# A change to a kernel

A Trainium2 kernel in raw Bass for eight cores. Each change is traced through the code before it is run; then its result is given, and at the end why.

## The inputs

From the reference program:

~~~python
kernel_name = 'mk_adj_resnorm_d1_adj_r2_4d41e1'
_drawn_inputs = setup_inputs
def setup_inputs(seed: int=0):
    np.random.seed(seed)
    _w = jnp.asarray
    def _rec_inputs():
        import jax
        import jax.numpy as jnp
        _gk = jax.random.key(seed)
        x = -0.003407 + 1.001 * jax.random.normal(jax.random.fold_in(_gk, 1), (64, 128, 64), jnp.float32)
        _w = (1.0 + jnp.arange(128, dtype=jnp.float32)) ** (-0.5)
        _w = _w / _w.mean()
        _pij = jnp.clip(0.125 * _w[:, None] * _w[None, :], 0.0, 1.0)
        _a = jax.random.uniform(jax.random.fold_in(_gk, 2), (64, 128, 128)) < _pij
        _a = jnp.logical_or(_a, jnp.swapaxes(_a, -1, -2))
        _a = jnp.logical_or(_a, jnp.eye(128, dtype=bool))
        _af = _a.astype(jnp.float32)
        _af = _af * jax.random.uniform(jax.random.fold_in(_gk, 3), (64, 128, 128), jnp.float32, 0.05, 0.999994)
        adj = _af
        return (x, adj)
    x, adj = _rec_inputs()
    def _L0_gnn_setup():
        import jax, jax.numpy as jnp
        import numpy as np
        B, N, F_IN, H = (4, 256, 64, 128)
        key = jax.random.key(seed)
        ks = jax.random.split(key, 14)
        s = lambda fan_in: 1.0 / np.sqrt(fan_in)
        inp = {'x': jax.random.normal(ks[0], (B, N, F_IN), dtype=jnp.float32), 'adj': jax.random.uniform(ks[1], (B, N, N), dtype=jnp.float32), 'skip_conn': 0, 'W_e1': jax.random.uniform(ks[2], (2 * F_IN, H), minval=-s(2 * F_IN), maxval=s(2 * F_IN)), 'b_e1': jax.random.uniform(ks[3], (H,), minval=-s(2 * F_IN), maxval=s(2 * F_IN)), 'W_e2': jax.random.uniform(ks[4], (H, H), minval=-s(H), maxval=s(H)), 'b_e2': jax.random.uniform(ks[5], (H,), minval=-s(H), maxval=s(H)), 'W_n1': jax.random.uniform(ks[6], (H, H), minval=-s(H), maxval=s(H)), 'b_n1': jax.random.uniform(ks[7], (H,), minval=-s(H), maxval=s(H)), 'W_n2': jax.random.uniform(ks[8], (H, H), minval=-s(H), maxval=s(H)), 'b_n2': jax.random.uniform(ks[9], (H,), minval=-s(H), maxval=s(H)), 'W_out': jax.random.uniform(ks[10], (F_IN + H, F_IN), minval=-s(F_IN + H), maxval=s(F_IN + H)), 'b_out': jax.random.uniform(ks[11], (F_IN + H,), minval=-s(F_IN + H), maxval=s(F_IN + H))[:F_IN]}
        return inp
    _L0_gnn_all = _L0_gnn_setup()
    _L0_gnn_in = {k: v for k, v in _L0_gnn_all.items() if k in ('W_e1', 'b_e1', 'W_e2', 'b_e2', 'W_n1', 'b_n1', 'W_n2', 'b_n2', 'W_out', 'b_out')}
    del _L0_gnn_all
    return {'x': x, 'adj': adj, 'L0_gnn_W_e1': _L0_gnn_in['W_e1'], 'L0_gnn_b_e1': _L0_gnn_in['b_e1'], 'L0_gnn_W_e2': _L0_gnn_in['W_e2'], 'L0_gnn_b_e2': _L0_gnn_in['b_e2'], 'L0_gnn_W_n1': _L0_gnn_in['W_n1'], 'L0_gnn_b_n1': _L0_gnn_in['b_n1'], 'L0_gnn_W_n2': _L0_gnn_in['W_n2'], 'L0_gnn_b_n2': _L0_gnn_in['b_n2'], 'L0_gnn_W_out': _L0_gnn_in['W_out'], 'L0_gnn_b_out': _L0_gnn_in['b_out']}
def setup_inputs(seed=0):
    import zlib
    import numpy as np
    out = dict(_drawn_inputs(seed))
    spreads = {}
    factors = {'L0_gnn_b_e1': 4.353, 'L0_gnn_b_n1': 8.0, 'L0_gnn_b_n2': 3.846}
    for name, (base, spread) in spreads.items():
        noise = np.random.default_rng([zlib.crc32(name.encode()), seed]).standard_normal(out[name].shape)
        drawn = base * np.exp(spread * noise) if base else spread * noise
        out[name] = jnp.asarray(drawn.astype(out[name].dtype))
    for name, factor in factors.items():
        out[name] = (out[name] * factor).astype(out[name].dtype)
    return out
~~~

## The kernel

This version passes the check below.

~~~python
from contextlib import ExitStack
import concourse.bass as bass
from concourse import mybir
ALU = mybir.AluOpType
ACT = mybir.ActivationFunctionType
F32 = mybir.dt.float32
BF16 = mybir.dt.bfloat16
CORES = 8
TJ = 8
BANK = 512
Z_RING = 3
Y_RING = 5
P_RING = 4
A_RING = 12
CHUNK = 2
FIRST_TILES = 8
COUPLES, LATE_COUPLES, END_COUPLES, MORE_FROM, END = 3, 4, 2, 4, 2
POOL_REST = 4
FIRST_Y = 4
DVE_FIRST, ACT_FIRST = (0, 1, 4, 5), (2, 3, 6, 7)
LATE = 2
RELU_LEAD = (3, 4, 5, 6, 7, 7)
WARM_FIRST, WARM_NEXT = 8, 7
DMA = 16
LN_EPS = 1e-5
GROUPS = ((0, 1), (2, 3), (4, 5), (6,), (7,))
PARTS = ((1, 3), (3, 5), (5, 7), (7, 8))
PE_VU, PE_ROWS = (8, 29, 52, 84), 21
ACT_VU, ACT_ROWS = ((0, 4), (1, 7), (3, 3), (5, 3)), (1, 3)
PACK_CHUNK, X_CHUNK, NAT_CHUNK = 9, (11, 21, 36), (16, 32, 48, 56, 60)
ADD_EYE = 15
PE_NODE = (6, 10, 13)
ACT_BIAS, ACT_PREP, ACT_NODE, ACT_ROOT = (0, 6), (2, 1), (3, 5), 6
DVE_NORM = (29, 30, 30, 31, 31)
def build_gnn(nc, x_ones, adj_t, adj_n, adj_first, pack, edge_pack, node_pack, out_pack, out):
    K, B, N = x_ones.shape
    F = K - 1
    H = edge_pack.shape[0]
    TILES = N // TJ
    PAIRS = TILES // 2
    ALL = TILES * B
    CHUNKS = ALL // CHUNK
    HALF = BANK // N
    assert N == 128 and H == 128 and TJ == 2 * HALF and TILES % CHUNK == 0 and FIRST_TILES % CHUNK == 0
    assert sum(GROUPS, ()) == tuple(range(B)) and all(len(g) <= 2 for g in GROUPS)
    with ExitStack() as ctx:
        def sb(name, shape, dt=F32):
            return ctx.enter_context(nc.sbuf_tensor(name, shape, dt))
        def ps(name, shape):
            return ctx.enter_context(nc.psum_tensor(name, shape, F32))
        def sem(name):
            return ctx.enter_context(nc.semaphore(name))
        first_pack = sb("first_pack", [K, 2 * H + N])
        w_v, w_u = first_pack[:, 0:H], first_pack[:, H:2 * H]
        first_x = first_pack[:, 2 * H:2 * H + N]
        edge_sb = sb("edge_sb", [H, H + 1])
        w_e2, b_e2 = edge_sb[:, 0:H], edge_sb[:, H:H + 1]
        node_sb = sb("node_sb", [H, 2 * H + F + 2])
        w_n1, w_n2 = node_sb[:, 0:H], node_sb[:, H:2 * H]
        w_out_h = node_sb[:, 2 * H:2 * H + F]
        b_n1, b_n2 = node_sb[:, 2 * H + F:2 * H + F + 1], node_sb[:, 2 * H + F + 1:2 * H + F + 2]
        out_sb = sb("out_sb", [K, 2 * F])
        w_out_x, eye = out_sb[:, 0:F], out_sb[:, F:2 * F]
        neg_b_e2 = sb("neg_b_e2", [H, 1])
        mean_x = sb("mean_x", [K, 1])
        mean_h = sb("mean_h", [H, 1])
        spare_x = sb("spare_x", [K, F])
        spare_h = sb("spare_h", [H, F])
        x_sb = sb("x_sb", [K, B, N])
        adj_nat = sb("adj_nat", [N, B, N])
        adj_wide = sb("adj_wide", [H, A_RING, CHUNK, TJ, N])
        first_vu = sb("first_vu", [H, 2, N])
        vu = sb("vu", [H, len(PARTS), 2, 2, N])
        b_wide = sb("b_wide", [H, N])
        b_rows = sb("b_rows", [N, H])
        agg = sb("agg", [H, B, N])
        y_ring = sb("y_ring", [H, Y_RING, 2 * TJ, N])
        prod = sb("prod", [H, P_RING, TJ, N])
        node1 = sb("node1", [H, 2 * N])
        node2 = sb("node2", [H, 2 * N])
        squares = sb("squares", [N, 2, F])
        total = sb("total", [N, 2])
        var4 = sb("var4", [N, 2])
        inv2 = sb("inv2", [N, 2])
        std = sb("std", [N, 2])
        rstd = sb("rstd", [N, 2])
        quarter_eps = sb("quarter_eps", [N, 1])
        y_out = sb("y_out", [N, 2, 2, F])
        root_in = sb("root_in", [N, 1])
        zeros = sb("zeros", [H, 2 * N], BF16)
        z_ps = ps("z_ps", [H, Z_RING, TJ, N])
        act_bank = ps("act_bank", [H, BANK])
        first_ps = act_bank[:, 0:2 * N]
        first_sums = act_bank[:, 2 * N:4 * N].rearrange("p (s n) -> p s n", s=2)
        node_bank = ps("node_bank", [H, BANK])
        first_pack_in = sem("first_pack_in")
        edge_pack_in = sem("edge_pack_in")
        node_pack_in = sem("node_pack_in")
        out_pack_in = sem("out_pack_in")
        x_in = [sem(f"x_in_{part}") for part in range(len(PARTS))]
        adj_nat_in = [sem(f"adj_nat_in_{g}") for g in range(len(GROUPS))]
        neg_b_set = sem("neg_b_set")
        x0_in = sem("x0_in")
        root_in_set = sem("root_in_set")
        zeros_set = sem("zeros_set")
        eps_set = sem("eps_set")
        tile_in = [sem(f"tile_in_{t}") for t in range(FIRST_TILES)]
        adj_in = [sem(f"adj_in_{s}") for s in range(A_RING)]
        vu_done = sem("vu_done")
        first_saved = sem("first_saved")
        vu_saved = sem("vu_saved")
        rows_mm = sem("rows_mm")
        rows_saved = sem("rows_saved")
        b_wide_set = sem("b_wide_set")
        first_y_dve = sem("first_y_dve")
        first_y_act = sem("first_y_act")
        y_sum = sem("y_sum")
        y_ready = sem("y_ready")
        z_ready = sem("z_ready")
        z_free = sem("z_free")
        first_summed = sem("first_summed")
        first_saved_of = sem("first_saved_of")
        rest_set = sem("rest_set")
        eye_added = sem("eye_added")
        means_done = sem("means_done")
        out_weights_set = sem("out_weights_set")
        node_mm = sem("node_mm")
        node_act = sem("node_act")
        squared = sem("squared")
        root_done = sem("root_done")
        norm_step = sem("norm_step")
        stored = [sem(f"stored_{s}") for s in range(2)]
        NORM = len(DVE_NORM)
        LAST = len(GROUPS) - 1
        ends = {group[-1] + 1: g for g, group in enumerate(GROUPS)}
        def couples(tile):
            if tile >= ALL - END:
                return END_COUPLES
            return LATE_COUPLES if tile >= ALL - TILES + MORE_FROM else COUPLES
        def paired(tile, n):
            return n % 2 == 0 and n // 2 < couples(tile)
        def pieces(b):
            if b < B - 1:
                return [(0, TILES, COUPLES)]
            return [(0, MORE_FROM, COUPLES), (MORE_FROM, TILES - END, LATE_COUPLES)]
        def of_couples(a, piece, which):
            lo, hi, many = piece
            return a.rearrange("p (t q two) -> p t q two", q=TJ // 2, two=2)[:, lo:hi, 0:many, which]
        def relu_lead(pair):
            return min(RELU_LEAD[pair] if pair < len(RELU_LEAD) else pair + 2, PAIRS * B - 1)
        def z_of(tile):
            return z_ps[:, tile % Z_RING]
        def rows(a):
            return a.rearrange("p j i -> p (j i)")
        def node_ps(g):
            return (act_bank if g == LAST else node_bank)[:, 0:2 * N]
        def dev_ps(g):
            if g == LAST:
                return z_of(ALL)[:, HALF, 0:2 * F]
            return node_bank[:, 2 * N:2 * N + 2 * F]
        def std2(g):
            if g == LAST:
                return z_of(ALL)[:, HALF + 1, 0:2]
            return node_bank[:, 2 * N + 2 * F:2 * N + 2 * F + 2]
        def freed(tile, half):
            return 2 * tile + half + 1
        def v_of(b):
            return vu[:, (b - 1) // 2, 0, (b - 1) % 2, :] if b else first_vu[:, 0, :]
        def u_of(b):
            return vu[:, (b - 1) // 2, 1, (b - 1) % 2, :] if b else first_vu[:, 1, :]
        def flat(a):
            return a.rearrange("p b n -> p (b n)")
        block = ctx.enter_context(nc.Block())
        @block.sync
        def _(sp):
            def first_tile(t):
                dst = adj_wide[:, t // CHUNK, t % CHUNK].rearrange("p j i -> p (j i)")
                sp.dma_start(dst, adj_first[t]).then_inc(tile_in[t], DMA)
            def x_part(part):
                some = slice(*PARTS[part])
                sp.dma_start(x_sb[:, some], x_ones[:, some]).then_inc(x_in[part], DMA)
            def nat_part(g):
                some = slice(GROUPS[g][0], GROUPS[g][-1] + 1)
                sp.dma_start(adj_nat[:, some], adj_n[:, some]).then_inc(adj_nat_in[g], DMA)
            def adj_chunk(c):
                if c >= A_RING:
                    sp.wait_ge(z_free, freed((c - A_RING) * CHUNK + CHUNK - 1, 1))
                b, q = divmod(c, TILES // CHUNK)
                src = adj_t[b, q * CHUNK * TJ:(q + 1) * CHUNK * TJ, :].rearrange("j i -> (j i)")
                sp.dma_start(adj_wide[:, c % A_RING].rearrange("p t j i -> p (t j i)"),
                             src.partition_broadcast(H)).then_inc(adj_in[c % A_RING], DMA)
            def store(g):
                first, size = GROUPS[g][0], len(GROUPS[g])
                sp.wait_ge(norm_step, NORM * (g + 1))
                sp.dma_start(out[first:first + size].rearrange("b n f -> n b f"), y_out[:, g % 2, 0:size, :]
                             ).then_inc(stored[g % 2], DMA)
            sp.dma_start(first_pack[:], pack).then_inc(first_pack_in, DMA)
            sp.dma_start(edge_sb[:], edge_pack).then_inc(edge_pack_in, DMA)
            for t in range(FIRST_TILES):
                first_tile(t)
                if t == 5:
                    sp.dma_start(x_sb[:, 0:1], x_ones[:, 0:1]).then_inc(x0_in, DMA)
                    x_part(0)
            for c in range(FIRST_TILES // CHUNK, CHUNKS):
                adj_chunk(c)
                if c in X_CHUNK:
                    x_part(X_CHUNK.index(c) + 1)
                if c in NAT_CHUNK:
                    nat_part(NAT_CHUNK.index(c))
                if c == PACK_CHUNK:
                    sp.dma_start(node_sb[:], node_pack).then_inc(node_pack_in, DMA)
                    sp.dma_start(out_sb[:], out_pack).then_inc(out_pack_in, DMA)
                if c == 40:
                    store(0)
                if c == 56:
                    store(1)
            for g in range(2, LAST + 1):
                store(g)
            sp.wait_ge(stored[0], DMA * (LAST // 2 + 1))
            sp.wait_ge(stored[1], DMA * ((LAST + 1) // 2))
        @block.gpsimd
        def _(pool):
            def rest(b):
                pool.wait_ge(first_saved_of, b + 1)
                for piece in pieces(b):
                    first, second = of_couples(agg[:, b, :], piece, 0), of_couples(agg[:, b, :], piece, 1)
                    ins = nc.gpsimd.tensor_tensor(second, second, first, ALU.subtract)
                ins.then_inc(rest_set, 1)
            for pair in range(FIRST_Y // 2, PAIRS * B):
                b, p = divmod(pair, PAIRS)
                if pair == FIRST_Y // 2:
                    pool.wait_ge(first_saved, 1)
                if b and p == 0:
                    pool.wait_ge(vu_saved, (b + 1) // 2)
                if pair >= Y_RING:
                    pool.wait_ge(z_ready, 4 * (pair - Y_RING + 1))
                lo, at = max(0, FIRST_Y - 2 * pair) * TJ, p * 2 * TJ
                y = y_ring[:, pair % Y_RING, lo:, :]
                shape = [H, 2 * TJ - lo, N]
                each_v = v_of(b).unsqueeze(1).broadcast_to(shape)
                each_u = u_of(b)[:, at + lo:at + 2 * TJ].unsqueeze(2).broadcast_to(shape)
                nc.gpsimd.tensor_tensor(y, each_v, each_u, ALU.add).then_inc(y_sum, 1)
                if b and p == POOL_REST:
                    rest(b - 1)
                if pair == ADD_EYE:
                    pool.wait_ge(out_pack_in, DMA)
                    nc.gpsimd.tensor_tensor(w_out_x, w_out_x, eye, ALU.add).then_inc(eye_added, 1)
            rest(B - 1)
            pool.wait_ge(first_summed, ALL)
            pool.wait_ge(z_free, freed(ALL - 1, 0))
            piece = (TILES - END, TILES, END_COUPLES)
            first, second = of_couples(agg[:, B - 1, :], piece, 0), of_couples(agg[:, B - 1, :], piece, 1)
            nc.gpsimd.tensor_tensor(second, second, first, ALU.subtract).then_inc(rest_set, 1)
        @block.scalar
        def _(act):
            act.wait_ge(root_in_set, 1)
            nc.scalar.activation(root_in[:], root_in[:], ACT.Sqrt)
            def first_y(tile, nodes):
                for n in nodes:
                    j = tile * TJ + n
                    ins = nc.scalar.activation(y_ring[:, tile // 2, tile % 2 * TJ + n, :], first_vu[:, 0, :],
                                               ACT.Relu, bias=first_vu[:, 1, j:j + 1])
                    if n % HALF == HALF - 1:
                        ins.then_inc(first_y_act, 1)
            def save_vu(part):
                lo, hi = PARTS[part]
                act.wait_ge(vu_done, part + 2)
                src = node_bank[:].rearrange("p (s b n) -> p s b n", s=2, b=2)[:, :, 0:hi - lo, :]
                nc.scalar.activation(vu[:, part, :, 0:hi - lo, :], src, ACT.Copy).then_inc(vu_saved, 1)
            def save_rows():
                act.wait_ge(rows_mm, 1)
                nc.scalar.activation(b_rows[:], node_bank[:, 0:H], ACT.Copy).then_inc(rows_saved, 1)
            def relu_y(pair):
                act.wait_ge(y_sum, pair + 1 - FIRST_Y // 2)
                slot = y_ring[:, pair % Y_RING, max(0, FIRST_Y - 2 * pair) * TJ:, :]
                nc.scalar.activation(slot, slot, ACT.Relu).then_inc(y_ready, 1)
            def sum_firsts(tile):
                b, t = divmod(tile, TILES)
                for n in range(0, 2 * couples(tile), 2):
                    if n % HALF == 0:
                        act.wait_ge(z_free, freed(tile, n // HALF))
                    p = prod[:, tile % P_RING, n, :]
                    to = (agg if tile >= ALL - END else first_sums)[:, b if tile >= ALL - END else b % 2,
                                                                    t * TJ + n:t * TJ + n + 1]
                    ins = nc.scalar.activation(p, p, ACT.Copy, accum_out=to)
                ins.then_inc(first_summed, 1)
            def save_firsts(b):
                act.wait_ge(first_summed, TILES * b + pieces(b)[-1][1])
                for piece in pieces(b):
                    ins = nc.scalar.activation(of_couples(agg[:, b, :], piece, 0),
                                               of_couples(first_sums[:, b % 2, :], piece, 0), ACT.Copy)
                ins.then_inc(first_saved_of, 1)
            def spread_bias():
                act.wait_ge(zeros_set, 1)
                act.wait_ge(edge_pack_in, DMA)
                nc.scalar.activation(b_wide[:], zeros[:, 0:N], ACT.Identity, bias=b_e2).then_inc(b_wide_set, 1)
            def prepare():
                act.wait_ge(node_pack_in, DMA)
                nc.scalar.activation(spare_h[:], w_out_h, ACT.Copy, scale=-1.0 / F, accum_out=mean_h[:]
                                     ).then_inc(means_done, 1)
                act.wait_ge(eye_added, 1)
                nc.scalar.activation(spare_x[:], w_out_x, ACT.Copy, scale=-1.0 / F, accum_out=mean_x[:]
                                     ).then_inc(means_done, 1)
                act.wait_ge(means_done, 2)
                nc.scalar.activation(w_out_h, w_out_h, ACT.Identity, bias=mean_h[:]).then_inc(out_weights_set, 1)
                nc.scalar.activation(w_out_x, w_out_x, ACT.Identity, bias=mean_x[:]).then_inc(out_weights_set, 1)
            def node_relu(g, layer):
                dst, bias = ((node1, b_n1), (node2, b_n2))[layer]
                cols = len(GROUPS[g]) * N
                act.wait_ge(node_mm, 3 * g + layer + 1)
                nc.scalar.activation(dst[:, 0:cols], node_ps(g)[:, 0:cols], ACT.Relu, bias=bias
                                     ).then_inc(node_act, 1)
            def root(g):
                size = len(GROUPS[g])
                act.wait_ge(node_mm, 3 * g + 3)
                if g:
                    act.wait_ge(norm_step, NORM * g)
                for k in range(size):
                    ins = nc.scalar.activation(squares[:, k, :], dev_ps(g)[:, k * F:(k + 1) * F], ACT.Square,
                                               accum_out=total[:, k:k + 1])
                ins.then_inc(squared, 1)
                act.wait_ge(squared, g + 1)
                act.wait_ge(eps_set, 1)
                nc.scalar.activation(std2(g)[:, 0:size], total[:, 0:size], ACT.Sqrt, bias=quarter_eps[:],
                                     scale=0.25 / F).then_inc(root_done, 1)
            act.wait_ge(vu_done, 1)
            nc.scalar.activation(first_vu[:].rearrange("p s n -> p (s n)"), first_ps, ACT.Copy
                                 ).then_inc(first_saved, 1)
            act.wait_ge(first_saved, 1)
            first_y(0, ACT_FIRST)
            first_y(1, ACT_FIRST)
            first_y(2, range(TJ))
            relu_y(FIRST_Y // 2)
            for b in range(B):
                for p in range(PAIRS):
                    pair = PAIRS * b + p
                    for n in range(relu_lead(pair - 1) + 1 if pair else FIRST_Y // 2 + 1, relu_lead(pair) + 1):
                        relu_y(n)
                    if b and p == 0:
                        save_firsts(b - 1)
                    if b in ends and p in ACT_NODE:
                        node_relu(ends[b], ACT_NODE.index(p))
                    if b in ends and p == ACT_ROOT and ends[b] < LAST - 1:
                        root(ends[b])
                    if (b, p) in ACT_VU:
                        save_vu(ACT_VU.index((b, p)))
                    if (b, p) == ACT_ROWS:
                        save_rows()
                    if (b, p) == ACT_BIAS:
                        spread_bias()
                    if (b, p) == ACT_PREP:
                        prepare()
                    for tile in (2 * pair, 2 * pair + 1):
                        if tile == ALL - END:
                            save_firsts(B - 1)
                        sum_firsts(tile)
            node_relu(LAST, 0)
            root(LAST - 1)
            node_relu(LAST, 1)
            root(LAST)
        @block.vector
        def _(dve):
            nc.vector.memset(zeros[:], 0.0).then_inc(zeros_set, 1)
            nc.vector.memset(root_in[:], 1.0).then_inc(root_in_set, 1)
            nc.vector.memset(quarter_eps[:], 0.25 * LN_EPS).then_inc(eps_set, 1)
            dve.wait_ge(first_saved, 1)
            for tile, nodes in ((0, DVE_FIRST), (1, DVE_FIRST), (3, range(TJ))):
                for n in nodes:
                    j = tile * TJ + n
                    ins = nc.vector.tensor_scalar(y_ring[:, tile // 2, tile % 2 * TJ + n, :], first_ps[:, 0:N],
                                                  first_vu[:, 1, j:j + 1], 0.0, ALU.add, ALU.max)
                    if n % HALF == HALF - 1 or n % HALF == 1 and nodes == DVE_FIRST:
                        ins.then_inc(first_y_dve, 1)
            dve.wait_ge(edge_pack_in, DMA)
            nc.vector.tensor_scalar(neg_b_e2[:], b_e2, -1.0, None, ALU.mult).then_inc(neg_b_set, 1)
            dve.wait_ge(neg_b_set, 1)
            def adj_landed(tile):
                c = tile // CHUNK
                if tile < FIRST_TILES:
                    dve.wait_ge(tile_in[tile], DMA)
                elif tile % CHUNK == 0:
                    dve.wait_ge(adj_in[c % A_RING], DMA * (c // A_RING + (c % A_RING >= FIRST_TILES // CHUNK)))
            def adj_of(tile):
                return adj_wide[:, tile // CHUNK % A_RING, tile % CHUNK]
            def edges(tile, half):
                b, t = divmod(tile, TILES)
                dve.wait_ge(z_ready, 2 * tile + half + 1)
                if half == 0 and tile >= P_RING:
                    dve.wait_ge(first_summed, tile - P_RING + 1)
                for n in range(half * HALF, (half + 1) * HALF):
                    if tile == ALL - 1 and n == TJ - LATE:
                        dve.wait_ge(z_ready, 2 * ALL + 1)
                    if n % 2 and paired(tile, n - 1):
                        continue
                    last = n + paired(tile, n)
                    e = z_of(tile)[:, n:last + 1, :]
                    if tile == ALL - 1 and n >= TJ - LATE:
                        e = z_of(ALL)[:, n - TJ + LATE:last + 1 - TJ + LATE, :]
                    ins = nc.vector.scalar_tensor_tensor(
                        out=prod[:, tile % P_RING, n:last + 1, :] if paired(tile, n) else e, in0=e, scalar=neg_b_e2[:],
                        in1=adj_of(tile)[:, n:last + 1, :], op0=ALU.max, op1=ALU.mult,
                        accum_out=agg[:, b, t * TJ + last:t * TJ + last + 1])
                ins.then_inc(z_free, 1)
            def norm(g, step):
                size = len(GROUPS[g])
                if step == 0:
                    dve.wait_ge(squared, g + 1)
                    for k in range(size):
                        ins = nc.vector.tensor_scalar(var4[:, k:k + 1], total[:, k:k + 1], 0.25 / F, 0.25 * LN_EPS,
                                                      ALU.mult, ALU.add)
                if step == 1:
                    dve.wait_ge(root_done, g + 1)
                    ins = nc.vector.reciprocal(inv2[:, 0:size], std2(g)[:, 0:size])
                if step == 2:
                    dve.wait_ge(norm_step, NORM * g + 2)
                    for k in range(size):
                        ins = nc.vector.scalar_tensor_tensor(
                            out=std[:, k:k + 1], in0=var4[:, k:k + 1], scalar=inv2[:, k:k + 1],
                            in1=std2(g)[:, k:k + 1], op0=ALU.mult, op1=ALU.add)
                if step == 3:
                    dve.wait_ge(norm_step, NORM * g + 3)
                    ins = nc.vector.reciprocal(rstd[:, 0:size], std[:, 0:size])
                if step == 4:
                    dve.wait_ge(norm_step, NORM * g + 4)
                    if g >= 2:
                        dve.wait_ge(stored[g % 2], DMA * (g // 2))
                    for k in range(size):
                        ins = nc.vector.tensor_scalar(y_out[:, g % 2, k, :], dev_ps(g)[:, k * F:(k + 1) * F],
                                                      rstd[:, k:k + 1], None, ALU.mult)
                ins.then_inc(norm_step, 1)
            for b in range(B):
                for t in range(TILES):
                    tile = TILES * b + t
                    adj_landed(tile)
                    for half in range(2):
                        edges(tile, half)
                        for step, at in enumerate(DVE_NORM):
                            if b in ends and ends[b] < LAST - 1 and at == 2 * t + half:
                                norm(ends[b], step)
            for g in (LAST - 1, LAST):
                for step in range(NORM):
                    norm(g, step)
        @block.tensor
        def _(pe):
            def first_products():
                pe.wait_ge(first_pack_in, DMA)
                nc.tensor.matmul(first_ps[:, 0:N], w_v, first_x, start=True, stop=True)
                nc.tensor.matmul(first_ps[:, N:2 * N], w_u, first_x, start=True, stop=True).then_inc(vu_done, 1)
            def vu_products(part):
                lo, hi = PARTS[part]
                pe.wait_ge(x_in[part], DMA)
                if part == 1:
                    pe.wait_ge(rows_saved, 1)
                if part > 1:
                    pe.wait_ge(norm_step, NORM * (part - 1))
                for side, w in enumerate((w_v, w_u)):
                    ins = nc.tensor.matmul(node_bank[:, side * 2 * N:(side * 2 + hi - lo) * N], w,
                                           flat(x_sb[:, lo:hi]), start=True, stop=True)
                ins.then_inc(vu_done, 1)
            def bias_rows():
                pe.wait_ge(vu_saved, 1)
                pe.wait_ge(node_pack_in, DMA)
                pe.wait_ge(b_wide_set, 1)
                nc.tensor.matmul(node_bank[:, 0:H], b_wide[:], w_n1, start=True, stop=True).then_inc(rows_mm, 1)
            def z_half(tile, half):
                pair = tile // 2
                if tile < FIRST_Y:
                    if tile != 2:
                        pe.wait_ge(first_y_dve, 2 * min(tile, 2) + half + 1)
                    if tile != 3:
                        pe.wait_ge(first_y_act, 2 * tile + half + 1)
                elif half == 0 and tile % 2 == 0:
                    pe.wait_ge(y_ready, pair + 1 - FIRST_Y // 2)
                if tile >= Z_RING:
                    pe.wait_ge(z_free, freed(tile - Z_RING, half))
                at = tile % 2 * TJ + half * HALF
                y = y_ring[:, pair % Y_RING, at:at + HALF, :]
                z = z_of(tile)[:, half * HALF:(half + 1) * HALF, :]
                if tile < ALL - 1 or half == 0:
                    nc.tensor.matmul(rows(z), w_e2, rows(y), start=True, stop=True).then_inc(z_ready, 1)
                else:
                    early = HALF - LATE
                    nc.tensor.matmul(rows(z[:, 0:early]), w_e2, rows(y[:, 0:early]), start=True, stop=True
                                     ).then_inc(z_ready, 1)
                    pe.wait_ge(z_free, freed(ALL - Z_RING, 0))
                    nc.tensor.matmul(rows(z_of(ALL)[:, 0:LATE]), w_e2, rows(y[:, early:]), start=True, stop=True
                                     ).then_inc(z_ready, 1)
            def out_x_product(g, k, b):
                nc.tensor.matmul(dev_ps(g)[:, k * F:(k + 1) * F], x_sb[:, b, :], w_out_x, start=True, stop=False)
            def node_product(g, layer):
                first, size = GROUPS[g][0], len(GROUPS[g])
                cols = size * N
                if layer == 0:
                    pe.wait_ge(adj_nat_in[g], DMA)
                    if g == 0:
                        pe.wait_ge(x0_in, DMA)
                    if g < LAST:
                        pe.wait_ge(vu_saved, min(g + 2, len(PARTS)))
                    if g == 0:
                        pe.wait_ge(node_pack_in, DMA)
                    elif g < LAST:
                        pe.wait_ge(norm_step, NORM * g)
                    else:
                        pe.wait_ge(z_free, freed(ALL - Z_RING, 1))
                        for k, b in enumerate(GROUPS[g]):
                            out_x_product(g, k, b)
                        pe.wait_ge(first_saved_of, B)
                    nc.tensor.matmul(node_ps(g)[:, 0:cols], b_rows[:], flat(adj_nat[:, first:first + size]), start=True,
                                     stop=False)
                    pe.wait_ge(z_free, freed(TILES * (GROUPS[g][-1] + 1) - 1, 1))
                    pe.wait_ge(rest_set, GROUPS[g][-1] + 1 + (g == LAST))
                    nc.tensor.matmul(node_ps(g)[:, 0:cols], w_n1, flat(agg[:, first:first + size]), start=False,
                                     stop=True).then_inc(node_mm, 1)
                if layer == 1:
                    pe.wait_ge(node_act, 2 * g + 1)
                    nc.tensor.matmul(node_ps(g)[:, 0:cols], w_n2, node1[:, 0:cols], start=True, stop=True
                                     ).then_inc(node_mm, 1)
                if layer == 2:
                    if g == 0:
                        pe.wait_ge(out_weights_set, 2)
                    pe.wait_ge(node_act, 2 * g + 2)
                    for k, b in enumerate(GROUPS[g]):
                        if g < LAST:
                            out_x_product(g, k, b)
                        mm = nc.tensor.matmul(dev_ps(g)[:, k * F:(k + 1) * F], node2[:, k * N:(k + 1) * N], w_out_h, start=False, stop=True)
                    mm.then_inc(node_mm, 1)
            def keep_busy(times):
                for _ in range(times):
                    nc.tensor.matmul(rows(z_ps[:, 0, 0:2, :]), zeros[:, 0:H], zeros[:], start=True, stop=True)
            pe.wait_ge(zeros_set, 1)
            keep_busy(WARM_FIRST)
            first_products()
            keep_busy(WARM_NEXT)
            pe.wait_ge(edge_pack_in, DMA)
            for b in range(B):
                for t in range(TILES):
                    tile = TILES * b + t
                    for half in range(2):
                        z_half(tile, half)
                    if tile in PE_VU:
                        vu_products(PE_VU.index(tile))
                    if tile == PE_ROWS:
                        bias_rows()
                    if b in ends and t in PE_NODE:
                        node_product(ends[b], PE_NODE.index(t))
            for layer in range(3):
                node_product(LAST, layer)
def kernel(x, adj, L0_gnn_W_e1, L0_gnn_b_e1, L0_gnn_W_e2, L0_gnn_b_e2, L0_gnn_W_n1, L0_gnn_b_n1,
           L0_gnn_W_n2, L0_gnn_b_n2, L0_gnn_W_out, L0_gnn_b_out):
    import numpy as np
    import concourse.bacc as bacc
    from concourse.bass_utils import run_bass_kernel_spmd
    def laid(a):
        return np.ascontiguousarray(a)
    def column(a):
        return laid(np.asarray(a).reshape(-1, 1))
    def row(a):
        return laid(np.asarray(a).reshape(1, -1))
    x, adj = np.asarray(x), np.asarray(adj)
    features, hidden = x.shape[2], np.asarray(L0_gnn_W_e2).shape[0]
    x_t, adj_t, adj_n = x.transpose(2, 0, 1), adj.transpose(0, 2, 1), adj.transpose(1, 0, 2)
    x_ones = np.concatenate([x_t, np.ones((1,) + x_t.shape[1:], x.dtype)])
    w_e1 = np.asarray(L0_gnn_W_e1)
    for_v = np.concatenate([w_e1[features:], np.zeros((1, hidden), w_e1.dtype)])
    for_u = np.concatenate([w_e1[:features], row(L0_gnn_b_e1)])
    edge_pack = np.concatenate([np.asarray(L0_gnn_W_e2), column(L0_gnn_b_e2)], axis=1)
    w_out, b_out = np.asarray(L0_gnn_W_out), row(L0_gnn_b_out)
    node_pack = np.concatenate([np.asarray(L0_gnn_W_n1), np.asarray(L0_gnn_W_n2), w_out[features:],
                                column(L0_gnn_b_n1), column(L0_gnn_b_n2)], axis=1)
    eye = np.concatenate([np.eye(features, dtype=x.dtype), np.zeros((1, features), x.dtype)])
    out_pack = np.concatenate([np.concatenate([w_out[:features], b_out]), eye], axis=1)
    weights = {"edge_pack": laid(edge_pack), "node_pack": laid(node_pack), "out_pack": laid(out_pack)}
    per_core = x.shape[0] // CORES
    in_maps = []
    for core in range(CORES):
        mine = slice(core * per_core, (core + 1) * per_core)
        pack = np.concatenate([for_v, for_u, x_ones[:, core * per_core]], axis=1)
        adj_rows = adj_t[core * per_core, 0:FIRST_TILES * TJ].reshape(FIRST_TILES, 1, -1)
        adj_first = np.broadcast_to(adj_rows, (FIRST_TILES, hidden, adj_rows.shape[2]))
        in_maps.append({"x_ones": laid(x_ones[:, mine]), "adj_t": laid(adj_t[mine]), "adj_n": laid(adj_n[:, mine]),
                        "adj_first": laid(adj_first), "pack": laid(pack), **weights})
    nc = bacc.Bacc("TRN2", target_bir_lowering=False, num_devices=1)
    args = [nc.dram_tensor(name, a.shape, mybir.dt.from_np(a.dtype), kind="ExternalInput").ap()
            for name, a in in_maps[0].items()]
    out = nc.dram_tensor("out", (per_core,) + x.shape[1:], F32, kind="ExternalOutput").ap()
    build_gnn(nc, *args, out)
    result = run_bass_kernel_spmd(nc, in_maps, core_ids=list(range(CORES)))
    return np.concatenate([core["out"] for core in result.results], axis=0)
~~~

## The check

Each version is built for the chip and then run in the instruction-level simulator with its race detector on. The run must end, and the outputs must be finite and agree with the reference within bounds. A version can fail by a data race, a semaphore race, a deadlock, NaN or inf, wrong values, a read of memory that it has not written, or a refusal by the build. The simulator fills memory that was never written with NaN and refuses most reads of bytes that still belong to an earlier tile. The race detector takes semaphore waits and drains, with what follows from them, as order. Queue order serves between TensorE's matmuls and transposes, except in the row-tile case below; on another engine it does not order a compute instruction's write after an earlier compute instruction's read, whatever the distance. It also counts as data races, when nothing orders them, two engines on one PSUM bank and 32-partition quadrant, reads included; two matmuls from different row tiles of one tiling mode into one bank and quadrant; and two Pool instructions in which different Q7 cores both read or both write the same 16 partitions, the cores being counted from each operand's start partition. A wait on an engine's compute instruction covers its earlier compute instructions. Most reads of SBUF or PSUM bytes last written under another tensor's name are refused, padding included.

## Change 1, to the kernel above

~~~diff
--- before.py
+++ after.py
@@ -8,7 +8,7 @@
 CORES = 8
 TJ = 8
 BANK = 512
-Z_RING = 3
+Z_BANKS = 5
 Y_RING = 5
 P_RING = 4
 A_RING = 12
@@ -25,14 +25,14 @@
 LN_EPS = 1e-5
 GROUPS = ((0, 1), (2, 3), (4, 5), (6,), (7,))
 PARTS = ((1, 3), (3, 5), (5, 7), (7, 8))
-PE_VU, PE_ROWS = (8, 29, 52, 84), 21
-ACT_VU, ACT_ROWS = ((0, 4), (1, 7), (3, 3), (5, 3)), (1, 3)
+PE_VU, PE_ROWS = (6, 29, 52, 84), 21
+ACT_VU, ACT_ROWS = ((0, 2), (1, 7), (3, 3), (5, 3)), (1, 3)
 PACK_CHUNK, X_CHUNK, NAT_CHUNK = 9, (11, 21, 36), (16, 32, 48, 56, 60)
 ADD_EYE = 15
 PE_NODE = (6, 10, 13)
 ACT_BIAS, ACT_PREP, ACT_NODE, ACT_ROOT = (0, 6), (2, 1), (3, 5), 6
 DVE_NORM = (29, 30, 30, 31, 31)
-def build_gnn(nc, x_ones, adj_t, adj_n, adj_first, pack, edge_pack, node_pack, out_pack, out):
+def build_gnn(nc, x_ones, x_two, w_two, adj_t, adj_n, adj_first, pack, edge_pack, node_pack, out_pack, out):
     K, B, N = x_ones.shape
     F = K - 1
     H = edge_pack.shape[0]
@@ -53,8 +53,11 @@
         first_pack = sb("first_pack", [K, 2 * H + N])
         w_v, w_u = first_pack[:, 0:H], first_pack[:, H:2 * H]
         first_x = first_pack[:, 2 * H:2 * H + N]
-        edge_sb = sb("edge_sb", [H, H + 1])
-        w_e2, b_e2 = edge_sb[:, 0:H], edge_sb[:, H:H + 1]
+        edge_sb = sb("edge_sb", [H, H + 2])
+        w_e2, b_e2, b_e1 = edge_sb[:, 0:H], edge_sb[:, H:H + 1], edge_sb[:, H + 1:H + 2]
+        two_w = sb("two_w", [2 * F, 2 * H])
+        two_x = sb("two_x", [2 * F, len(PARTS), N])
+        half_b_e1 = sb("half_b_e1", [H, 1])
         node_sb = sb("node_sb", [H, 2 * H + F + 2])
         w_n1, w_n2 = node_sb[:, 0:H], node_sb[:, H:2 * H]
         w_out_h = node_sb[:, 2 * H:2 * H + F]
@@ -88,19 +91,22 @@
         y_out = sb("y_out", [N, 2, 2, F])
         root_in = sb("root_in", [N, 1])
         zeros = sb("zeros", [H, 2 * N], BF16)
-        z_ps = ps("z_ps", [H, Z_RING, TJ, N])
+        z_ps = ps("z_ps", [H, Z_BANKS, HALF, N])
         act_bank = ps("act_bank", [H, BANK])
+        side_ps = ps("side_ps", [H, 2, BANK])
+        node_bank = side_ps[:, 1]
         first_ps = act_bank[:, 0:2 * N]
         first_sums = act_bank[:, 2 * N:4 * N].rearrange("p (s n) -> p s n", s=2)
-        node_bank = ps("node_bank", [H, BANK])
         first_pack_in = sem("first_pack_in")
         edge_pack_in = sem("edge_pack_in")
         node_pack_in = sem("node_pack_in")
         out_pack_in = sem("out_pack_in")
         x_in = [sem(f"x_in_{part}") for part in range(len(PARTS))]
+        two_w_in = sem("two_w_in")
+        half_b_set = sem("half_b_set")
+        out_x_in = [sem(f"out_x_in_{g}") for g in range(len(GROUPS))]
         adj_nat_in = [sem(f"adj_nat_in_{g}") for g in range(len(GROUPS))]
         neg_b_set = sem("neg_b_set")
-        x0_in = sem("x0_in")
         root_in_set = sem("root_in_set")
         zeros_set = sem("zeros_set")
         eps_set = sem("eps_set")
@@ -148,26 +154,28 @@
             return a.rearrange("p (t q two) -> p t q two", q=TJ // 2, two=2)[:, lo:hi, 0:many, which]
         def relu_lead(pair):
             return min(RELU_LEAD[pair] if pair < len(RELU_LEAD) else pair + 2, PAIRS * B - 1)
-        def z_of(tile):
-            return z_ps[:, tile % Z_RING]
+        def z_of(tile, half):
+            return z_ps[:, (2 * tile + half) % Z_BANKS]
+        def z_bank_freed(tile, half):
+            return 2 * tile + half - Z_BANKS + 1
         def rows(a):
             return a.rearrange("p j i -> p (j i)")
         def node_ps(g):
             return (act_bank if g == LAST else node_bank)[:, 0:2 * N]
         def dev_ps(g):
             if g == LAST:
-                return z_of(ALL)[:, HALF, 0:2 * F]
+                return z_of(ALL, 1)[:, 0, 0:2 * F]
             return node_bank[:, 2 * N:2 * N + 2 * F]
         def std2(g):
             if g == LAST:
-                return z_of(ALL)[:, HALF + 1, 0:2]
+                return z_of(ALL, 1)[:, 1, 0:2]
             return node_bank[:, 2 * N + 2 * F:2 * N + 2 * F + 2]
         def freed(tile, half):
             return 2 * tile + half + 1
         def v_of(b):
-            return vu[:, (b - 1) // 2, 0, (b - 1) % 2, :] if b else first_vu[:, 0, :]
+            return vu[:, (b - 1) // 2, (b - 1) % 2, 0, :] if b else first_vu[:, 0, :]
         def u_of(b):
-            return vu[:, (b - 1) // 2, 1, (b - 1) % 2, :] if b else first_vu[:, 1, :]
+            return vu[:, (b - 1) // 2, (b - 1) % 2, 1, :] if b else first_vu[:, 1, :]
         def flat(a):
             return a.rearrange("p b n -> p (b n)")
         block = ctx.enter_context(nc.Block())
@@ -177,11 +185,11 @@
                 dst = adj_wide[:, t // CHUNK, t % CHUNK].rearrange("p j i -> p (j i)")
                 sp.dma_start(dst, adj_first[t]).then_inc(tile_in[t], DMA)
             def x_part(part):
-                some = slice(*PARTS[part])
-                sp.dma_start(x_sb[:, some], x_ones[:, some]).then_inc(x_in[part], DMA)
+                sp.dma_start(two_x[:, part], x_two[:, part]).then_inc(x_in[part], DMA)
             def nat_part(g):
                 some = slice(GROUPS[g][0], GROUPS[g][-1] + 1)
                 sp.dma_start(adj_nat[:, some], adj_n[:, some]).then_inc(adj_nat_in[g], DMA)
+                sp.dma_start(x_sb[:, some], x_ones[:, some]).then_inc(out_x_in[g], DMA)
             def adj_chunk(c):
                 if c >= A_RING:
                     sp.wait_ge(z_free, freed((c - A_RING) * CHUNK + CHUNK - 1, 1))
@@ -198,8 +206,8 @@
             sp.dma_start(edge_sb[:], edge_pack).then_inc(edge_pack_in, DMA)
             for t in range(FIRST_TILES):
                 first_tile(t)
-                if t == 5:
-                    sp.dma_start(x_sb[:, 0:1], x_ones[:, 0:1]).then_inc(x0_in, DMA)
+                if t == 4:
+                    sp.dma_start(two_w[:], w_two).then_inc(two_w_in, DMA)
                     x_part(0)
             for c in range(FIRST_TILES // CHUNK, CHUNKS):
                 adj_chunk(c)
@@ -265,8 +273,9 @@
             def save_vu(part):
                 lo, hi = PARTS[part]
                 act.wait_ge(vu_done, part + 2)
-                src = node_bank[:].rearrange("p (s b n) -> p s b n", s=2, b=2)[:, :, 0:hi - lo, :]
-                nc.scalar.activation(vu[:, part, :, 0:hi - lo, :], src, ACT.Copy).then_inc(vu_saved, 1)
+                act.wait_ge(half_b_set, 1)
+                src = side_ps[:, 0:hi - lo, 0:2 * N].rearrange("p b (s n) -> p b s n", s=2)
+                nc.scalar.activation(vu[:, part, 0:hi - lo], src, ACT.Identity, bias=half_b_e1[:]).then_inc(vu_saved, 1)
             def save_rows():
                 act.wait_ge(rows_mm, 1)
                 nc.scalar.activation(b_rows[:], node_bank[:, 0:H], ACT.Copy).then_inc(rows_saved, 1)
@@ -374,6 +383,7 @@
             dve.wait_ge(edge_pack_in, DMA)
             nc.vector.tensor_scalar(neg_b_e2[:], b_e2, -1.0, None, ALU.mult).then_inc(neg_b_set, 1)
             dve.wait_ge(neg_b_set, 1)
+            nc.vector.tensor_scalar(half_b_e1[:], b_e1, 0.5, None, ALU.mult).then_inc(half_b_set, 1)
             def adj_landed(tile):
                 c = tile // CHUNK
                 if tile < FIRST_TILES:
@@ -393,9 +403,9 @@
                     if n % 2 and paired(tile, n - 1):
                         continue
                     last = n + paired(tile, n)
-                    e = z_of(tile)[:, n:last + 1, :]
+                    e = z_of(tile, half)[:, n - half * HALF:last + 1 - half * HALF, :]
                     if tile == ALL - 1 and n >= TJ - LATE:
-                        e = z_of(ALL)[:, n - TJ + LATE:last + 1 - TJ + LATE, :]
+                        e = z_of(ALL, 0)[:, n - TJ + LATE:last + 1 - TJ + LATE, :]
                     ins = nc.vector.scalar_tensor_tensor(
                         out=prod[:, tile % P_RING, n:last + 1, :] if paired(tile, n) else e, in0=e, scalar=neg_b_e2[:],
                         in1=adj_of(tile)[:, n:last + 1, :], op0=ALU.max, op1=ALU.mult,
@@ -453,9 +463,14 @@
                     pe.wait_ge(rows_saved, 1)
                 if part > 1:
                     pe.wait_ge(norm_step, NORM * (part - 1))
-                for side, w in enumerate((w_v, w_u)):
-                    ins = nc.tensor.matmul(node_bank[:, side * 2 * N:(side * 2 + hi - lo) * N], w,
-                                           flat(x_sb[:, lo:hi]), start=True, stop=True)
+                if part == 0:
+                    pe.wait_ge(two_w_in, DMA)
+                for side in range(2):
+                    for k in range(hi - lo):
+                        rows_k = slice(k * F, (k + 1) * F)
+                        ins = nc.tensor.matmul(side_ps[:, k, side * N:(side + 1) * N],
+                                               two_w[rows_k, side * H:(side + 1) * H], two_x[rows_k, part],
+                                               start=True, stop=True)
                 ins.then_inc(vu_done, 1)
             def bias_rows():
                 pe.wait_ge(vu_saved, 1)
@@ -471,19 +486,19 @@
                         pe.wait_ge(first_y_act, 2 * tile + half + 1)
                 elif half == 0 and tile % 2 == 0:
                     pe.wait_ge(y_ready, pair + 1 - FIRST_Y // 2)
-                if tile >= Z_RING:
-                    pe.wait_ge(z_free, freed(tile - Z_RING, half))
+                if z_bank_freed(tile, half) > 0:
+                    pe.wait_ge(z_free, z_bank_freed(tile, half))
                 at = tile % 2 * TJ + half * HALF
                 y = y_ring[:, pair % Y_RING, at:at + HALF, :]
-                z = z_of(tile)[:, half * HALF:(half + 1) * HALF, :]
+                z = z_of(tile, half)
                 if tile < ALL - 1 or half == 0:
                     nc.tensor.matmul(rows(z), w_e2, rows(y), start=True, stop=True).then_inc(z_ready, 1)
                 else:
                     early = HALF - LATE
                     nc.tensor.matmul(rows(z[:, 0:early]), w_e2, rows(y[:, 0:early]), start=True, stop=True
                                      ).then_inc(z_ready, 1)
-                    pe.wait_ge(z_free, freed(ALL - Z_RING, 0))
-                    nc.tensor.matmul(rows(z_of(ALL)[:, 0:LATE]), w_e2, rows(y[:, early:]), start=True, stop=True
+                    pe.wait_ge(z_free, z_bank_freed(ALL, 0))
+                    nc.tensor.matmul(rows(z_of(ALL, 0)[:, 0:LATE]), w_e2, rows(y[:, early:]), start=True, stop=True
                                      ).then_inc(z_ready, 1)
             def out_x_product(g, k, b):
                 nc.tensor.matmul(dev_ps(g)[:, k * F:(k + 1) * F], x_sb[:, b, :], w_out_x, start=True, stop=False)
@@ -492,8 +507,7 @@
                 cols = size * N
                 if layer == 0:
                     pe.wait_ge(adj_nat_in[g], DMA)
-                    if g == 0:
-                        pe.wait_ge(x0_in, DMA)
+                    pe.wait_ge(out_x_in[g], DMA)
                     if g < LAST:
                         pe.wait_ge(vu_saved, min(g + 2, len(PARTS)))
                     if g == 0:
@@ -501,7 +515,7 @@
                     elif g < LAST:
                         pe.wait_ge(norm_step, NORM * g)
                     else:
-                        pe.wait_ge(z_free, freed(ALL - Z_RING, 1))
+                        pe.wait_ge(z_free, z_bank_freed(ALL, 1))
                         for k, b in enumerate(GROUPS[g]):
                             out_x_product(g, k, b)
                         pe.wait_ge(first_saved_of, B)
@@ -563,7 +577,9 @@
     w_e1 = np.asarray(L0_gnn_W_e1)
     for_v = np.concatenate([w_e1[features:], np.zeros((1, hidden), w_e1.dtype)])
     for_u = np.concatenate([w_e1[:features], row(L0_gnn_b_e1)])
-    edge_pack = np.concatenate([np.asarray(L0_gnn_W_e2), column(L0_gnn_b_e2)], axis=1)
+    edge_pack = np.concatenate([np.asarray(L0_gnn_W_e2), column(L0_gnn_b_e2), column(L0_gnn_b_e1)], axis=1)
+    w_sides = np.concatenate([w_e1[features:], w_e1[:features]], axis=1)
+    w_two = laid(np.concatenate([w_sides, w_sides]))
     w_out, b_out = np.asarray(L0_gnn_W_out), row(L0_gnn_b_out)
     node_pack = np.concatenate([np.asarray(L0_gnn_W_n1), np.asarray(L0_gnn_W_n2), w_out[features:],
                                 column(L0_gnn_b_n1), column(L0_gnn_b_n2)], axis=1)
@@ -577,7 +593,9 @@
         pack = np.concatenate([for_v, for_u, x_ones[:, core * per_core]], axis=1)
         adj_rows = adj_t[core * per_core, 0:FIRST_TILES * TJ].reshape(FIRST_TILES, 1, -1)
         adj_first = np.broadcast_to(adj_rows, (FIRST_TILES, hidden, adj_rows.shape[2]))
-        in_maps.append({"x_ones": laid(x_ones[:, mine]), "adj_t": laid(adj_t[mine]), "adj_n": laid(adj_n[:, mine]),
+        x_mine = x_t[:, mine]
+        x_two = np.concatenate([x_mine[:, 1::2], x_mine[:, [2, 4, 6, 0]]])
+        in_maps.append({"x_ones": laid(x_ones[:, mine]), "x_two": laid(x_two), "w_two": w_two, "adj_t": laid(adj_t[mine]), "adj_n": laid(adj_n[:, mine]),
                         "adj_first": laid(adj_first), "pack": laid(pack), **weights})
     nc = bacc.Bacc("TRN2", target_bir_lowering=False, num_devices=1)
     args = [nc.dram_tensor(name, a.shape, mybir.dt.from_np(a.dtype), kind="ExternalInput").ap()
~~~

### Trace

1. Inventory, in diff order.
 - Constants: `Z_RING = 3` becomes `Z_BANKS = 5`; `PE_VU[0]` goes from 8 to 6, `ACT_VU[0]` from (0,4) to (0,2).
 - Signature: adds `x_two`, `w_two`.
 - SBUF: `edge_sb` gains a `b_e1` column; `two_w`, `two_x`, `half_b_e1` are new.
 - PSUM: `z_ps` is [H,5,4,128]; `side_ps` is [H,2,512]; `node_bank` becomes `side_ps[:, 1]`.
 - Semaphores: `two_w_in`, `half_b_set`, `out_x_in[g]` come, `x0_in` goes.
 - Helpers: `z_of(tile, half)`, `z_bank_freed`, `dev_ps`, `std2`, `v_of`, `u_of`.
 - SP: `x_part` loads `two_x`; `nat_part` also loads `x_sb`; `two_w` is loaded at t == 4.
 - ACT: `save_vu` uses Identity with a bias. DVE: one more `tensor_scalar`; `edges` indexes by half.
 - PE: `vu_products` uses 64-row operands; `z_half` and `node_product` have new waits.
 - Host: `edge_pack`, `w_two`, `x_two` and the map order.

2. PSUM space. HALF = 512//128 = 4, so each `z_ps` index is 4·128·4 = 2048 bytes, one bank. Five plus `act_bank` plus two in `side_ps` is 8 banks, exactly all. The old total was 6+1+1. Every old use of `Z_RING` and one-argument `z_of` is replaced.

3. z ring. Let q = 2·tile + half, bank q%5. `z_bank_freed` = q−4, and DVE increments `z_free` once per half, so `z_free` ≥ q−4 means half q−5 has finished.
 - q=0..4: no wait; banks 0..4. `keep_busy` wrote bank 0 earlier on PE with full-height operands, where queue order serves.
 - q=5 (tile 2, half 1): bank 0, waits for 1, half 0 done.
 - q=100: bank 0, waits for 96, half 95 done, also bank 0.
 - q=255: bank 0, waits for 251, half 250 done.
 Does ACT still read a z bank after `z_free`? `sum_firsts` reads `prod`, in SBUF; closed.

4. `edges` indexing. For half 1, n=4..7 gives `n - half * HALF` = 0..3. Couples start at even n and stay inside a half. Tile 127 has `END_COUPLES` = 2, so n=4..7 are single: n=4,5 use bank 0, elements 0 and 1, matching `z[:, 0:early]` with early = 2. For n=6,7 it reads `z_of(ALL, 0)[:, 0]` and `[:, 1]`, bank 256%5 = 1, matching the late matmul's `[:, 0:LATE]`.

5. End-of-kernel banks. Late matmul: bank 1 was last used by q=251; `z_bank_freed(ALL, 0)` = 252 says half 251 is done. The late `z_ready` is the 257th increment and DVE waits for 2·128+1 = 257. `dev_ps(LAST)` is bank 257%5 = 2, last used by q=252; the wait is 253, so half 252 is done. DVE then only uses banks 3, 4, 0 and 1, so the early `out_x_product` meets no other engine in bank 2. `std2` is element 1 of that bank, columns 128:130, clear of the 64 output columns at 0. The order among root, norm and PE there is still by `node_mm`, `root_done` and `norm_step`.

6. Row tiles in `vu_products`. `rows_k` is 0:64 or 64:128 for both operands, so the row tiles are 0 and 64. Do two row tiles meet in one bank? Output `side_ps[:, k, ...]` puts k=0 in bank 6 and k=1 in bank 7. Side 0 and side 1 of one k share a bank but come from the same row tile, at columns 0:128 and 128:256. The second `start=True` clears only bits, and side 0's data stays, as the Trainium skill's PSUM page states. The increment sits on the last matmul; the TensorE page says that MATMULs start and end in program order even across packed tiles. The operands are equal in height and start partition, and 64 is a legal tile start.

7. Reuse of banks 6 and 7.
 - Part 0 (tile 6): first use of both; `node_bank` has no earlier writer.
 - `bias_rows` writes bank 7 after `vu_saved` 1.
 - Part 1 waits `rows_saved` 1, which follows `rows_mm`, which followed `vu_saved` 1. Bank 6 is therefore read out too.
 - Part 2 waits `norm_step` 5: group 0's chain began after `vu_saved` 2 and has ended.
 - Part 3 waits 10: group 1 began after `vu_saved` 3. Then `node_product(2)` and `(3)` wait for 4.
 All cross-row-tile rewrites and the two-bank ACT read are ordered by semaphores.

8. `save_vu` shapes. Source: `side_ps[:, 0:hi-lo, 0:256]` as p b s n; destination `vu[:, part, 0:hi-lo]` as b, s, n. `v_of` reads `[(b-1)%2, 0]`, `u_of` `[(b-1)%2, 1]`: consistent. Part 3 has hi−lo = 1 and touches only k=0; index 1 there is never read, since b=7 gives (7−1)%2 = 0. Each side receives half of `b_e1`, so v+u carries it once; v and u are used only in that sum. Graph 0 keeps the ones-row path. `half_b_e1` is written by DVE after `edge_pack_in`, and ACT waits `half_b_set`.

9. Host data. `x_mine[:, 1::2]` is graphs 1,3,5,7, the parts' first members; `[2,4,6,0]` are the second ones, with a dummy. Stacking gives [128,4,128], matching `two_x`. `w_sides` has v weights first, then u, matching side 0 and 1; doubled, it is [128,256]. `edge_pack` is 130 wide, as is `edge_sb`. Dictionary order x_ones, x_two, w_two, adj_t, adj_n, adj_first, pack, edge, node, out equals the signature.

10. Moved `x_sb`. Its sole reader left is `out_x_product`; the first graph's layer uses `first_x`. `nat_part(g)` loads exactly the group's slices and layer 0 waits `out_x_in[g]` before any read by that group, the last group included. Five chunk numbers cover g=0..4, the last 60 < 64. `two_x` and `two_w` are waited through `x_in[part]` and `two_w_in` at part 0.

11. Deadlock from the earlier save or the shorter ring? At (0,2) ACT has summed tiles 0..3 and prepared pairs through 5. PE must pass q=13, needing `z_free` 9, that is tile 4 half 0, which needs `first_summed` 1: already given. Pool's pair 5 needs `z_ready` 4. SP has issued both loads without a blocking wait. At ACT (1,7), PE tile 29 needs q=59, `z_free` 55, tile 27 half 0, whose `first_summed` is 24; ACT has reached 30. At group 0's first node relu (pair 19), PE tile 38 needs `z_free` 73, tile 36, with `first_summed` 33; ACT has 38. The later cases at tiles 52 and 84 have the same slack: ACT has summed tiles through 53 and 85.

12. Space and legality. New SBUF is about 3 KiB on roughly 185 KiB, below 208. ACT reads PSUM and writes SBUF; the new DVE operation is SBUF only.

13. Weighing: no fault was found. The riskiest access is the pair of 64-row tiles beside K=128 matmuls in `side_ps`; `side_ps[:, k, ...]` keeps tiles in separate banks, and the `rows_saved`, `norm_step` and `vu_saved` waits order reuse. The forecast is a pass.

Verdict before the run: it passes the check (chance of passing: 88 in 100).

### Result

The version passed the check. It also gave the right result on a Trainium2 chip.

## Why change 1 passed

A near version failed with a data race:

~~~text
PsumBankConflict: PSUM bank conflict (core 0): PE WRITE(side_ps) and the earlier Activation WRITE(side_ps) both use PSUM bank 6, partitions 0-31, and nothing orders them: the earlier instruction is Activation instruction #33 and engine PE is only synchronized with Activation instructions through #20.
Prior Instruction I-404 : ACT Activation wait:S[z_free]>=8 out=[dt.float32@prod_set+3584:[[4096, 128], [1, 128]], dt.float32@side_ps_set+284:[[1024, 128], [1, 1]]] in=[dt.float32@prod_set+3584:[[4096, 128], [1, 128]], 0, 1, 0] func=ActivationFunctionType.Copy  update:S[first_summed]++1
[cut]
~~~

From that version to this one (the hunks that bear on the fault; 6 others are left out):

~~~diff
--- before.py
+++ after.py
@@ -9,5 +9,5 @@
 TJ = 8
 BANK = 512
-Z_RING = 3
+Z_BANKS = 5
 Y_RING = 5
 P_RING = 4
@@ -92,7 +92,8 @@
         root_in = sb("root_in", [N, 1])
         zeros = sb("zeros", [H, 2 * N], BF16)
-        z_ps = ps("z_ps", [H, Z_RING, TJ, N])
+        z_ps = ps("z_ps", [H, Z_BANKS, HALF, N])
+        act_bank = ps("act_bank", [H, BANK])
         side_ps = ps("side_ps", [H, 2, BANK])
-        act_bank, node_bank = side_ps[:, 0], side_ps[:, 1]
+        node_bank = side_ps[:, 1]
         first_ps = act_bank[:, 0:2 * N]
         first_sums = act_bank[:, 2 * N:4 * N].rearrange("p (s n) -> p s n", s=2)
~~~

The new matmuls could most easily have collided in PSUM with ScalarE's running sums. `vu_products(0)` writes `side_ps[:, 0, ...]` after tile 6, while `sum_firsts` keeps writing `first_sums` through `accum_out`. At that point the PE waits cover at most tile 0's sums: the `y_ready` count that `z_half` needs at tile 6 comes from a relu before the first sum, `z_free` 9 follows only from `first_summed` 1 (step 11), and part 0 itself waits only on `x_in` and `two_w_in`.

What keeps it right is `act_bank = ps("act_bank", [H, BANK])`, a bank of its own. `Z_BANKS = 5` pays for it: 5 + 1 + 2 = 8 banks. `side_ps[:, 0]` then holds only the v and u products, read out by `save_vu`.

The near version had `act_bank, node_bank = side_ps[:, 0], side_ps[:, 1]`. Its message names an ACT write at `side_ps_set+284`, which is 256 + 3·8 + 4: `first_sums`, tile 3, n = 4. The printed wait `z_free>=8` equals `freed(3, 1)`. PE was ordered with ACT only through #20, and the write was #33. The PE instruction is cut, but the printed code leaves only `vu_products(0)`: `first_products` ran before any sum, and every later PE write to `side_ps[:, 0]` waits for ACT work after #33. The columns differ (0 to 255 against 284), but the Trainium skill's PSUM page and the checker both go by bank and quadrant. The shorter z ring holds because `z_bank_freed` waits for the half five earlier in the same bank.

The trace in hindsight. The forecast was right. Step 2 carries the real protection, since it counts `act_bank` as a separate bank, but it treats this only as a space total. Step 7 calls part 0 the "first use of both" banks, which is true only because of that separation, and does not mention `first_sums`. Step 13 ranks the 64-row tiles as the riskiest access; the near version's run shows the ScalarE sums beside them were the sharper risk. The result settles the row tiles kept apart by `side_ps[:, k, ...]`, the five-bank ring and the progress argument of step 11, in the simulator; the chip run separately gave the right result.

To carry over. When matmuls get an extra PSUM bank, check which other engine still writes any columns of that bank at that moment, such as `accum_out` sums, and whether a wait orders the two; disjoint columns do not help.
